# A change to a kernel

A Trainium2 kernel in raw Bass. Each change is traced through the code before it is run; then its result is given, and at the end why.

## The inputs

From the reference program:

~~~python
kernel_name = 'mk_prb_d1_jaxref_r8_b2efb3'
~~~

The reference program's inputs, by name, type and shape:

~~~text
L0_attn_x: float32 [8, 1024, 128]
L0_attn_ln_w: float32 [128]
L0_attn_ln_b: float32 [128]
L0_attn_W_in: float32 [772, 128]
L0_attn_conv_w: float32 [512, 4]
L0_attn_conv_b: float32 [512]
L0_attn_dt_bias: float32 [4]
L0_attn_A_log: float32 [4]
L0_attn_D: float32 [4]
L0_attn_rms_w: float32 [256]
L0_attn_W_out: float32 [128, 256]
L0_ffn_kernel_router_DE: float32 [128, 8]
L0_ffn_kernel_gating_EDF: float32 [8, 128, 256]
L0_ffn_kernel_up_EDF: float32 [8, 128, 256]
L0_ffn_kernel_down_EFD: float32 [8, 256, 128]
~~~

## The kernel

This version passes the check below. Parts that the changes do not touch are left out, as marked.

~~~python
from contextlib import ExitStack
import concourse.bass as bass
from concourse import mybir
F32 = mybir.dt.float32
F32R = mybir.dt.float32r
BF16 = mybir.dt.bfloat16
I32 = mybir.dt.int32
ALU = mybir.AluOpType
ACT = mybir.ActivationFunctionType
AX = mybir.AxisListType.X
P = 128
NB, SEQ, D = 8, 1024, 128
NT = NB * SEQ // P
NH, HD = 4, 64
DI = NH * HD
NS = 128
CONV = DI + 2 * NS
TAPS = 4
PADW = 4
SW = SEQ + PADW
GT = 512
GC = GT // P
NG = NB * SEQ // GT
SC = SEQ // P
NCT = CONV // P
NAT = NCT + DI // P
XT0, BT, CT, ZT0 = 0, 2, 3, 4
ORDER = (BT, CT, XT0, XT0 + 1, ZT0, ZT0 + 1)
HALO = TAPS - 1
E, F = 8, 256
K = 2
ROUTE = E + NH
PS = 2 * P
MP = K * NT * P // PS + E
ROW = D + 4
R = 4
EPS = 1e-5
EXP_FLOOR = -104.0
MASKED = -1.0e30
def program(nc, x, ln_w, ln_b, w_in_t, w_dt, conv_w, conv_b, dt_bias, a_log, d_skip, rms_w, w_out_t,
            router, gate_w, up_w, down_w, out):
    ctx = ExitStack()
    with ctx:
        def sb(name, shape, dt=F32):
            return ctx.enter_context(nc.sbuf_tensor(name, shape, dt))
        def sem(name):
            return ctx.enter_context(nc.semaphore(name))
        bank = [ctx.enter_context(nc.psum_tensor(f"bank{i}", [P, 512], F32)) for i in range(8)]
        slots_d = nc.dram_tensor("slots_d", (MP * PS, ROW), F32, kind="Internal").ap()
        moe_d = nc.dram_tensor("moe_d", (K * NT * P, D), F32, kind="Internal").ap()
        cs_d = nc.dram_tensor("cs_d", (2, NT * NH * P), F32, kind="Internal").ap()
        ncs_d = nc.dram_tensor("ncs_d", (2 * NH, NT, P), F32, kind="Internal").ap()
# ... lines 53 to 62 left out
        ident = sb("ident", [P, P])
# ... lines 64 to 93 left out
        b_sb = sb("b_sb", [P, 2, NS])
# ... lines 95 to 141 left out
        a_xn, a_tp, a_xt, a_xw, a_hi, a_lo, a_rt, a_rs = (sem(n) for n in (
            "a_xn", "a_tp", "a_xt", "a_xw", "a_hi", "a_lo", "a_rt", "a_rs"))
        a_exp, dabs, dexp, adt_done, cs_ps, cs_copied, e_done, dsub_done, csT_ps, csp_done = (sem(n) for n in (
            "a_exp", "dabs", "dexp", "adt_done", "cs_ps", "cs_copied", "e_done", "dsub_done", "csT_ps", "csp_done"))
        gap_done, gap_exp, oh_done, rank_ps, top2_done, top2_exp, dp_done, dp_exp, slots_done, eid_done = (
            sem(n) for n in ("gap_done", "gap_exp", "oh_done", "rank_ps", "top2_done", "top2_exp", "dp_done",
                             "dp_exp", "slots_done", "eid_done"))
        proj_ps, proj_done, halo_done, tap0_done, taps_done, silu_done, gate_silu = (sem(n) for n in (
            "proj_ps", "proj_done", "halo_done", "tap0_done", "taps_done", "silu_done", "gate_silu"))
        (dd_done, l_done, front_done, b_done, m_done, xdt_done, xde_done, mid_done, yo_done, y_done, keep_done,
         state_done, yt_done, skip_done, gate_done, sq_done, o_done, o_kept, row_done, xn_done) = (sem(n) for n in (
            "dd_done", "l_done", "front_done", "b_done", "m_done", "xdt_done", "xde_done", "mid_done", "yo_done",
            "y_done", "keep_done", "state_done", "yt_done", "skip_done", "gate_done", "sq_done", "o_done", "o_kept",
            "row_done", "xn_done"))
        (xt_done, xts_done, gu_done, silu_m, h_done, ht_done, hts_done, id_done, out_done, ym_done) = (
            sem(n) for n in ("xt_done", "xts_done", "gu_done", "silu_m", "h_done", "ht_done", "hts_done", "id_done",
                             "out_done", "ym_done"))
        ms_done, rms_sq, rms_done, resid_done, moe_sum, part_done, total_done = (sem(n) for n in (
            "ms_done", "rms_sq", "rms_done", "resid_done", "moe_sum", "part_done", "total_done"))
        def heads_b(t, n):
            return t[:, n, :].unsqueeze(2).broadcast_to([P, NH, HD])
        def by_head(t):
            return t.rearrange("p (h c) -> p h c", h=NH)
        def tile_ix(nn):
            return bass.ds(nn, 1)
        def heads_b2(t, nn):
            return t[:, tile_ix(nn), :].rearrange("p a h -> p (a h)").unsqueeze(2).broadcast_to([P, NH, HD])
        def store_sum(sp, k):
            sp.wait_ge(total_done, k + 1)
            o = (k % 2) * 3072
            sp.dma_start(out[:, 8 * k:8 * k + 8, :].rearrange("p t d -> p (t d)"), act[:, o:o + 1024])\
                .then_inc(st_sum[k % 2], 16)
        block = ctx.enter_context(nc.Block())
        def over_sequences(eng, body):
            body(0)
            with eng.Fori(1, NB - 1) as b:
                body(b)
            body(NB - 1)
        def over_pairs(eng, stages):
            lags = [lag for _, lag in stages]
            lo = 1 + -(-max(lags) // R)
            hi = (MP + min(lags)) // R
            def turn(m, checked):
                for r in range(R):
                    for fn, lag in stages:
                        if not checked or 0 <= m * R + r - lag < MP:
                            fn(m + (r - lag) // R, (r - lag) % R)
            for m in range(lo):
                turn(m, True)
            with eng.Fori(lo, hi) as m:
                turn(m, False)
            for m in range(hi, -(-(MP + max(lags)) // R)):
                turn(m, True)
        def is_first(m):
            return isinstance(m, int) and m <= 0
        def is_last(b):
            return isinstance(b, int) and b == NB - 1
        def group_act(g):
            return act[:, (g % 2) * NAT * GT:(g % 2 + 1) * NAT * GT].rearrange("p (t n) -> p t n", n=GT)
        def in_group(j):
            return slice((j % GC) * P, (j % GC + 1) * P)
        @block.sync
        def _(sp):
# ... lines 205 to 227 left out
            def dd_loads(b):
                for i in range(SC // 2):
                    if not (is_first(b) and i < 2):
                        sp.wait_ge(dd_done, b * SC + 2 * i - 2)
                    n = b * SC + 2 * i
                    sp.dma_start(dd_l[0:8, i % 2, :, :].bitcast(F32), ncs_d[:, bass.ds(n, 2), :])\
                        .then_inc(ld_dd[i % 2], 16)
                    sp.dma_start(dd_r[8:10, i % 2, :].bitcast(F32), cs_d[:, bass.ds(n * NH * P, 2 * NH * P)])\
                        .then_inc(ld_dd[i % 2], 16)
            over_sequences(sp, dd_loads)
            sp.wait_ge(gate_done, NT)
            sp.wait_ge(mid_done, NT)
            sp.dma_start(gu_sb.rearrange("p (e g f) -> p e g f", e=E, g=2)[:, :, 0, :],
                         gate_w.rearrange("e d f -> d e f")).then_inc(ld_moe_w, 16)
# ... lines 242 to 247 left out
            def slot_load(m, r):
                if not is_first(m):
                    sp.wait_ge(id_done, (m - 1) * R + r + 1)
                sp.dma_start(rows[:, r, :, :], slots_d[bass.ds((m * R + r) * PS, PS), :]
                             .rearrange("(p c) v -> p c v", c=2)).then_inc(ld_slot[r], 16)
# ... lines 253 to 272 left out
        def _(pool):
            n = [0]
            def chain(ins):
                n[0] += 1
                ins.then_inc(pool_chain, 1)
                pool.wait_ge(pool_chain, n[0])
# ... lines 279 to 301 left out
            chain(pool.iota(tokid, pattern=[[P, NT]], base=0, channel_multiplier=1))
            pool.tensor_copy(ident_b[:, :], ident[:, :]).then_inc(consts, 1)
            pool.wait_ge(norm_done, 2)
            pool.wait_ge(st_zero, 16 * 8)
            pool.wait_ge(slots_done, 1)
            def inputs_to_end(nn, u):
                pool.wait_ge(xdt_done, nn + 1)
                nc.gpsimd.tensor_tensor(by_head(xde[:, u, :]), by_head(xdt[:, u, :]), heads_b2(e_end, nn),
                                        ALU.mult).then_inc(xde_done, 1)
            def scatter(b, j):
                nn, r = b * SC + j, j % R
# ... lines 313 to 324 left out
                for c in range(K):
                    nc.gpsimd.indirect_dma_start(
                        out=slots_d, out_offset=bass.IndirectOffsetOnAxis(ap=slot_st[:, r, c:c + 1], axis=0),
                        in_=rows[:, r, c, :], in_offset=None).then_inc(scat[r], 16)
            def sequence(b):
                for j in range(SC):
                    nn = b * SC + j
                    if j:
                        pool.wait_ge(state_done, nn)
                        nc.gpsimd.tensor_tensor(by_head(state_k[:, :]), by_head(state[:, :]),
                                                heads_b2(e_tot, nn), ALU.mult).then_inc(keep_done, 1)
                    if not (is_last(b) and j == SC - 1):
                        inputs_to_end(nn + 1, (j + 1) % 2)
                    scatter(b, j)
            inputs_to_end(0, 0)
            over_sequences(pool, sequence)
            def moe_scatter(m, r):
                pool.wait_ge(id_done, m * R + r + 1)
                pool.wait_ge(ym_done, m * R + r + 1)
                pool.sem_inc(scatters, 1)
                for c in range(2):
                    nc.gpsimd.indirect_dma_start(
                        out=moe_d, out_offset=bass.IndirectOffsetOnAxis(ap=slot_st[:, r, c:c + 1], axis=0),
                        in_=ym[r][:, c * D:(c + 1) * D], in_offset=None,
                        bounds_check=K * NT * P - 1, oob_is_err=False).then_inc(st_moe[r], 16)
            over_pairs(pool, [(moe_scatter, 0)])
            for k in range(8):
# ... lines 352 to 356 left out
        def _(act_e):
            A = nc.scalar.activation
            n = [0]
            def chain(ins):
                n[0] += 1
                ins.then_inc(act_chain, 1)
                act_e.wait_ge(act_chain, n[0])
# ... lines 364 to 368 left out
            A(a_pos, alog_in, ACT.Exp).then_inc(a_exp, 1)
            A(w_hi[:, :], w_raw, ACT.Copy).then_inc(w_hi_done, 1)
            for i in range(2):
                A(wo_sb[:, i, :], wo_raw[:, i, :], ACT.Copy, scale=rms_c[:, i:i + 1]).then_inc(w_hi_done, 1)
            def group(it):
                for u in range(2):
                    g = it * 2 + u
                    act_e.wait_ge(a_tp, g + 1)
                    if not is_first(it):
                        act_e.wait_ge(a_rt, g - 1)
                        act_e.wait_ge(a_lo, g - 1)
                    A(xt_g[u], bank[u][:, :], ACT.Copy).then_inc(a_xt, 1)
                    A(xwf[u], bank[u][:, :], ACT.Identity, bias=lnb_c, scale=lnw_c).then_inc(a_xw, 1)
                    act_e.wait_ge(sq_q, 1)
                    act_e.wait_ge(a_xw, g + 1)
                    A(xw_hi[:, bass.ds(it * SW + PADW + u * GT, GT)], xwf[u], ACT.Copy).then_inc(a_hi, 1)
            group(0)
            with act_e.Fori(1, NB) as it:
# ... lines 387 to 403 left out
            act_e.wait_ge(eid_done, 1)
            def keep_proj(g6, i, par):
                act_e.wait_ge(proj_ps, g6 + i + 1)
                t = ORDER[i]
                A(proj[:, t, HALO:] if t < NCT else group_act(par)[:, t, :], bank[0][:, :], ACT.Copy)\
                    .then_inc(proj_done, 1)
            def tap0(g6, i, par):
                act_e.wait_ge(proj_done, g6 + i + 1)
                t = ORDER[i]
                A(group_act(par)[:, t, :], proj[:, t, HALO:], ACT.Identity, bias=cb_c[:, t:t + 1],
                  scale=taps[:, t, HALO:]).then_inc(tap0_done, 1)
            def halo(g, par):
                src = proj[:, :, GT:] if par else xw_hi[:, 0:HALO].bitcast(F32).unsqueeze(1).broadcast_to([P, NCT, HALO])
                A(proj[:, :, 0:HALO], src, ACT.Copy).then_inc(halo_done, 1)
                act_e.wait_ge(halo_done, g + 1)
            def silu(g, par):
                act_e.wait_ge(taps_done, (g + 1) * NCT * HALO)
                act_e.wait_ge(proj_done, (g + 1) * NAT)
                conv, gate = (act[:, (par * NAT + t) * GT:(par * NAT + t + n) * GT]
                              for t, n in ((0, NCT), (NCT, NAT - NCT)))
                A(conv, conv, ACT.Silu).then_inc(silu_done, 1)
                A(gate, gate, ACT.Silu).then_inc(gate_silu, 1)
            def decays(nn, u):
                act_e.wait_ge(dd_done, nn + 1)
                A(l_sb[:, u, :], bank[2][:, :], ACT.Exp).then_inc(l_done, 1)
            halo(0, 0)
            for i in range(NAT):
                keep_proj(0, i, 0)
                if i < NCT:
                    tap0(0, i, 0)
            silu(0, 0)
            decays(0, 0)
            def row(nn, r, uses):
                act_e.wait_ge(norm_done, 2)
                if uses is not None:
                    act_e.wait_ge(scat[r], 16 * K * uses)
                t = tile_ix(nn)
                A(rows[:, r, 0, 0:D], x_sb[:, t, :].rearrange("p a d -> p (a d)"), ACT.Identity,
                  bias=nmr1[:, t], scale=r1[:, t]).then_inc(xn_done, 1)
            def keep_out(nn):
                act_e.wait_ge(norm_done, 2)
                act_e.wait_ge(o_done, nn + 1)
                act_e.wait_ge(xn_done, nn + 1)
                A(x_sb[:, tile_ix(nn), :].rearrange("p a d -> p (a d)"), bank[7][:, 0:D], ACT.Copy)
                A(ssq[:, tile_ix(nn)], bank[7][:, D:D + 1], ACT.Copy).then_inc(o_kept, 1)
            def square(nn, u):
                act_e.wait_ge(gate_done, nn + 1)
                A(sq[:, u, :], yg[:, u, :], ACT.Square).then_inc(sq_done, 1)
            def sequence(b):
                first, last = is_first(b), is_last(b)
                for j in range(SC):
                    nn, q, g = b * SC + j, j % GC, j // GC
                    more = not (last and g == 1)
                    nxt, g6 = b * 2 + g + 1, (b * 2 + g + 1) * NAT
                    if not (last and j == SC - 1):
                        decays(nn + 1, (j + 1) % 2)
                    if more and q == 0:
                        halo(nxt, 1 - g)
                    if more and q < 3:
                        keep_proj(g6, 2 * q, 1 - g)
                    if more and q == 0:
                        tap0(g6, 0, 1 - g)
                    if more and q == 3:
                        silu(nxt, 1 - g)
                    if not (first and j < 4):
                        keep_out(nn - 4)
                    if not (first and j < 2):
                        square(nn - 2, j % 2)
                    if more and q == 1:
                        tap0(g6, 2, 1 - g)
                    row(nn, j % R, None if first and j < R else b * 2 + j // R)
                    if more and q < 3:
                        keep_proj(g6, 2 * q + 1, 1 - g)
                    if more and q < 2:
                        tap0(g6, 2 * q + 1, 1 - g)
            over_sequences(act_e, sequence)
            keep_out(NT - 4)
            keep_out(NT - 3)
            for n_ in (NT - 2, NT - 1):
                square(n_, n_ % 2)
            for n_ in (NT - 2, NT - 1):
                keep_out(n_)
            act_e.wait_ge(ms_done, 1)
            A(t_b, t_a, ACT.Sqrt).then_inc(rms_sq, 1)
            def silu_pair(m, r):
                act_e.wait_ge(gu_done, m * R + r + 1)
                for c in range(2):
                    a = A(l_sb[:, r % 2, c * F:(c + 1) * F], bank[2 + 2 * (r % 2) + c][:, 0:F], ACT.Silu)
                a.then_inc(silu_m, 1)
            def hidden_keep(m, r):
                act_e.wait_ge(ht_done, m * R + r + 1)
                A(ht[r % 2], bank[6 + r % 2][:, :], ACT.Copy).then_inc(hts_done, 1)
            over_pairs(act_e, [(silu_pair, 1), (hidden_keep, 2)])
            act_e.wait_ge(rms_done, 1)
            for k in range(8):
                act_e.wait_ge(ld_sum[k % 2], 48 * (k // 2 + 1))
                for i in range(8):
                    t, o = 8 * k + i, (k % 2) * 3072 + i * D
                    A(act[:, o:o + D], act[:, o:o + D], ACT.Identity, bias=nmr1[:, t:t + 1],
                      scale=r12[:, t:t + 1]).then_inc(resid_done, 1)
        @block.tensor
        def _(pe):
            mm = nc.tensor.matmul
            pe.wait_ge(lnb_done, 1)
            mm(bank[7][:, 0:NH], lnb_b[:, :], wdt_sb[:, :], start=True, stop=True).then_inc(dtb_ps, 1)
            pe.wait_ge(wdt_done, 1)
            pe.wait_ge(consts, 2)
            def group(it):
                for u in range(2):
                    g = it * 2 + u
                    for i in range(4):
                        pe.wait_ge(a_xn, g * 4 + i + 1)
                        if i == 0 and not is_first(it):
                            pe.wait_ge(a_xt, g - 1)
                            pe.wait_ge(a_xw, g - 1)
# ... lines 519 to 535 left out
            csf = cs_sb[:, :, :].rearrange("p t h -> p (t h)")
            nc.tensor.transpose(bank[6][:, 0:P], csf[:, 0:P], ident[:, :])
            nc.tensor.transpose(bank[6][:, P:2 * P], csf[:, P:2 * P], ident[:, :]).then_inc(csT_ps, 1)
            pe.wait_ge(oh_done, 1)
            ohf = oh_b.rearrange("p t e -> p (t e)")
# ... lines 541 to 544 left out
            for done in (a_hi, a_xt, a_xw, a_rs):
                pe.wait_ge(done, NG)
            pe.wait_ge(a_lo, NG)
            def project(b, half, g6, i):
                if not (isinstance(g6, int) and g6 + i < 1):
                    pe.wait_ge(proj_done, g6 + i)
                t = ORDER[i]
                c = slice(DI + t * P, DI + (t + 1) * P) if t < NCT else slice((t - NCT) * P, (t - NCT + 1) * P)
                for a, (w, v) in enumerate(((w_hi, xw_hi), (w_hi, xw_lo), (w_lo, xw_hi))):
                    m = mm(bank[0][:, :], w[:, c], v[:, bass.ds(b * SW + PADW + half * GT, GT)], start=(a == 0),
                           stop=(a == 2))
                m.then_inc(proj_ps, 1)
            def exponents(b, j):
                nn, pr, o = b * SC + j, (j // 2) % 2, j % 2
                pe.wait_ge(ld_dd[pr], 32 * (b * 2 + j // 4 + 1))
                if not (is_first(b) and j < 1):
                    pe.wait_ge(l_done, nn)
                mm(bank[2][:, :], dd_l[:, pr, o, :], dd_r[:, pr, o * NH * P:(o + 1) * NH * P], start=True, stop=False)
                mm(bank[2][:, :], ident_b[:, :], mask_b[:, :].unsqueeze(1).broadcast_to([P, NH, P]),
                   start=False, stop=True).then_inc(dd_done, 1)
            def front(b, j):
                if j % GC == 0:
                    pe.wait_ge(silu_done, b * 2 + j // GC + 1)
                ab, cs, fb = group_act(j // GC), in_group(j), bank[3 + j % 2]
                mm(fb[:, 0:P], ab[:, BT, cs], ab[:, CT, cs], start=True, stop=True)
                for i, t in enumerate((XT0, XT0 + 1, BT)):
                    tp = nc.tensor.transpose(fb[:, (i + 1) * P:(i + 2) * P], ab[:, t, cs], ident[:, :])
                tp.then_inc(front_done, 1)
            def middle(b, j):
                nn, u = b * SC + j, j % 2
                if is_first(b) and j < 1:
                    pe.wait_ge(m_done, 1)
                else:
                    pe.wait_ge(y_done, nn)
                pe.wait_ge(xde_done, nn + 1)
                for h in range(NH):
                    mm(bank[5][:, h * HD:(h + 1) * HD], m_sb[:, u, h * P:(h + 1) * P],
                       xdt[:, u, h * HD:(h + 1) * HD], start=True, stop=True)
                if j:
                    mm(bank[5][:, DI:2 * DI], group_act(j // GC)[:, CT, in_group(j)], state[:, :], start=True, stop=True)
                mm(bank[6][:, 0:DI], b_sb[:, u, :], xde[:, u, :], start=True, stop=True).then_inc(mid_done, 1)
            def turn_y(nn, u, early):
                pe.wait_ge(y_done, nn + 1)
                if not early:
                    pe.wait_ge(skip_done, nn)
                for c in range(2):
                    tp = nc.tensor.transpose(bank[1][:, c * P:(c + 1) * P], y_sb[:, u, c * P:(c + 1) * P], ident[:, :])
                tp.then_inc(yt_done, 1)
            def project_out(nn, u, early):
                pe.wait_ge(sq_done, nn + 1)
                if not early:
                    pe.wait_ge(o_kept, nn)
                for c in range(2):
                    mm(bank[7][:, 0:D], yg[:, u, c * P:(c + 1) * P], wo_sb[:, c, :], start=(c == 0), stop=(c == 1))
                for c in range(2):
                    m = mm(bank[7][:, D:D + 1], sq[:, u, c * P:(c + 1) * P], ones[:, 0:1], start=(c == 0),
                           stop=(c == 1))
                m.then_inc(o_done, 1)
            pe.wait_ge(e_done, 2)
            pe.wait_ge(csp_done, 4)
            for i in range(NAT):
                project(0, 0, 0, i)
            exponents(0, 0)
            front(0, 0)
            def sequence(b):
                first, last = is_first(b), is_last(b)
                for j in range(SC):
                    nn, q, g = b * SC + j, j % GC, j // GC
                    ahead = not (last and j == SC - 1)
                    more = not (last and g == 1) and q < 3
                    nxt = (b if g == 0 else b + 1), 1 - g, (b * 2 + g + 1) * NAT
                    if ahead:
                        exponents(b, j + 1)
                    if ahead and q < 3:
                        front(b, j + 1)
                    if more:
                        project(*nxt, 2 * q)
                    if not (first and j < 3):
                        project_out(nn - 3, (j - 3) % 2, first and j < 4)
                    middle(b, j)
                    if not (first and j < 1):
                        turn_y(nn - 1, (j - 1) % 2, first and j < 2)
                    if more:
                        project(*nxt, 2 * q + 1)
                    if ahead and q == 3:
                        front(b, j + 1)
            over_sequences(pe, sequence)
            project_out(NT - 3, (NT - 3) % 2, False)
            turn_y(NT - 1, (NT - 1) % 2, False)
            project_out(NT - 2, (NT - 2) % 2, False)
            project_out(NT - 1, (NT - 1) % 2, False)
            pe.wait_ge(o_kept, NT)
            pe.wait_ge(ld_moe_w, 48)
            def expert(m, r):
                return pe.value_load(eid[0:1, bass.ds(m * R + r, 1)], min_val=0, max_val=E - 1)
            def gate_up(m, r):
                ex = expert(m, r)
                pe.wait_ge(xts_done, m * R + r + 1)
                for c in range(2):
                    gu = mm(bank[2 + 2 * (r % 2) + c][:, :], xdt[:, r % 2, c * P:(c + 1) * P],
                            gu_sb[:, bass.ds(ex * (2 * F), 2 * F)], start=True, stop=True)
                gu.then_inc(gu_done, 1)
            def turn_x(m, r):
                pe.wait_ge(ld_slot[r], 16 * (m + 1))
                for c in range(2):
                    tp = nc.tensor.transpose(bank[0][:, c * P:(c + 1) * P], rows[:, r, c, 0:D], ident[:, :])
                tp.then_inc(xt_done, 1)
            def turn_h(m, r):
                pe.wait_ge(h_done, m * R + r + 1)
                for i in range(4):
                    tp = nc.tensor.transpose(bank[6 + r % 2][:, i * P:(i + 1) * P], m_sb[:, r % 2, i * P:(i + 1) * P],
                                             ident[:, :])
                tp.then_inc(ht_done, 1)
            def down(m, r):
                ex = expert(m, r)
                pe.wait_ge(hts_done, m * R + r + 1)
                if not (is_first(m) and r < 1):
                    pe.wait_ge(ym_done, m * R + r)
                for c in range(2):
                    for f in range(2):
                        o = mm(bank[1][:, c * D:(c + 1) * D], ht[r % 2][:, (2 * c + f) * P:(2 * c + f + 1) * P],
                               dn_sb[:, bass.ds(ex * (2 * D) + f * D, D)], start=(f == 0), stop=(f == 1))
                o.then_inc(out_done, 1)
            over_pairs(pe, [(gate_up, 1), (turn_x, 0), (turn_h, 2), (down, 3)])
        @block.vector
        def _(dve):
            V = nc.vector
            n = [0]
            def chain(ins):
                n[0] += 1
                ins.then_inc(dve_chain, 1)
                dve.wait_ge(dve_chain, n[0])
# ... lines 677 to 691 left out
            chain(V.tensor_scalar(var, var, 1.0 / D, None, ALU.mult))
            V.tensor_scalar(t_a, var, EPS, None, ALU.add).then_inc(var_done, 1)
            dve.wait_ge(sq_r1, 1)
            chain(V.reciprocal(r1, t_b))
            chain(V.tensor_tensor(t_b, r1, r1, ALU.mult))
            chain(V.tensor_tensor(t_b, t_b, var, ALU.mult))
            V.tensor_scalar(q_in, t_b, EPS, None, ALU.add).then_inc(q_done, 1)
            dve.wait_ge(sq_q, 1)
            chain(V.reciprocal(r12, sq2))
# ... lines 701 to 704 left out
            chain(V.memset(lnb_b[:, :], 1.0))
            V.tensor_scalar(lnb_b[:, :], lnb_b[:, :], lnb_c, None, ALU.mult).then_inc(lnb_done, 1)
            V.tensor_scalar(rdt_w[:, E:ROUTE], wdt_sb[:, :], lnw_c, None, ALU.mult).then_inc(wdt_done, 1)
            dve.wait_ge(a_exp, 1)
            chain(V.tensor_scalar(a_neg, a_pos, -1.0, None, ALU.mult))
# ... lines 710 to 714 left out
            for i in range(2):
                for a in range(2):
                    last = V.tensor_copy(dd_r[0:8, i, a * NH * P:(a + 1) * NH * P], ddr0[0:8, :])
            last.then_inc(wdve_done, 1)
            V.tensor_copy(rev, rev_i)
            V.tensor_copy(iota_f, iota_r)
# ... lines 721 to 723 left out
            def norm_group(it, u):
                g = it * 2 + u
                if not is_first(it):
                    dve.wait_ge(a_tp, g - 1)
                for i in range(4):
                    t = bass.ds(it * 8 + u * 4 + i, 1)
                    V.tensor_scalar(xn2[u][:, i * P:(i + 1) * P], x_sb[:, t, :].rearrange("p a d -> p (a d)"),
                                    nm[:, t], r12[:, t], ALU.add, ALU.mult).then_inc(a_xn, 1)
            def low_part(it, u):
                g = it * 2 + u
                dve.wait_ge(a_hi, g + 1)
                c = bass.ds(it * SW + PADW + u * GT, GT)
                V.tensor_tensor(xw_lo[:, c], xwf[u], xw_hi[:, c].bitcast(F32), ALU.subtract).then_inc(a_lo, 1)
                dve.wait_ge(a_rt, g + 1)
                V.tensor_copy(route_sb[:, bass.ds(g * 4, 4), :],
                              bank[4 + u][:, 0:4 * ROUTE].rearrange("p (t c) -> p t c", c=ROUTE)).then_inc(a_rs, 1)
# ... lines 740 to 746 left out
            low_part(NB - 1, 1)
            dve.wait_ge(a_rs, NG)
            def over_tok(c):
                return c.unsqueeze(1).broadcast_to([P, NT, NH])
# ... lines 751 to 772 left out
            chain(V.tensor_tensor(th[3], th[5], cs_sb[:, :, :], ALU.subtract))
            V.tensor_scalar(th[3], th[3], 0.0, None, ALU.min).then_inc(dsub_done, 1)
            dve.wait_ge(csT_ps, 1)
            tp = bank[6][:, 0:2 * P].rearrange("p (k l) -> p k l", k=2)
            hi, lo, nhi, nlo = (csp[:, i, :, :] for i in range(4))
            V.tensor_copy(hi, tp).then_inc(csp_done, 1)
            dve.wait_ge(csp_done, 1)
            V.tensor_tensor(lo, tp, hi.bitcast(F32), ALU.subtract).then_inc(csp_done, 1)
            dve.wait_ge(csp_done, 2)
            V.tensor_scalar(nhi, hi.bitcast(F32), -1.0, None, ALU.mult).then_inc(csp_done, 1)
            V.tensor_scalar(nlo, lo.bitcast(F32), -1.0, None, ALU.mult).then_inc(csp_done, 1)
            def over_e(c):
                return c.unsqueeze(2).broadcast_to([P, NT, E])
            def over_t(c):
                return c.unsqueeze(1).broadcast_to([P, NT, E])
# ... lines 788 to 790 left out
            chain(V.tensor_tensor(gap, lg, over_e(tv[0]), ALU.subtract))
            V.tensor_scalar(gap, gap, EXP_FLOOR, None, ALU.max).then_inc(gap_done, 1)
            dve.wait_ge(gap_done, 1)
            chain(V.scalar_tensor_tensor(out=pick, in0=gap, scalar=0.0, in1=over_t(rev), op0=ALU.is_ge,
# ... lines 795 to 822 left out
            chain(V.tensor_tensor(pos, pos, cnt, ALU.subtract))
            chain(V.tensor_scalar(cnt_i, incl[:, NT - 1, :], float(PS - 1), None, ALU.add))
            chain(V.tensor_scalar(cnt_i, cnt_i, PS.bit_length() - 1, None, ALU.arith_shift_right))
            chain(V.tensor_copy(ntl, cnt_i))
            chain(V.memset(base, 0.0))
            for e in range(1, E):
                chain(V.tensor_tensor(base[:, e:e + 1], base[:, e - 1:e], ntl[:, e - 1:e], ALU.add))
            chain(V.tensor_scalar(base_s, base, float(PS), None, ALU.mult))
            chain(V.tensor_tensor(pos, pos, over_t(base_s), ALU.add))
            for c, oh in enumerate((oh0, oh1)):
                chain(V.tensor_tensor(pick, oh, pos, ALU.mult))
                chain(V.tensor_reduce(tv[8], pick, AX, ALU.add))
                chain(V.tensor_copy(slot_i[:, :, c], tv[8]))
            dve.wait_ge(dp_exp, 1)
            chain(V.tensor_scalar(tv[8], tv[7], 1.0, None, ALU.add))
            chain(V.reciprocal(tv[9], tv[8]))
            chain(V.tensor_tensor(meta[:, :, 1, 1], tv[7], tv[9], ALU.mult))
            V.tensor_copy(meta[:, :, 0, 1], tv[9]).then_inc(slots_done, 1)
            chain(V.memset(eid_f[0:1, :], 0.0))
            for e in range(1, E):
                chain(V.scalar_tensor_tensor(out=eid_f[0:1, :], in0=iota_f[0:1, :], scalar=base[0:1, e:e + 1],
                                             in1=eid_f[0:1, :], op0=ALU.is_ge, op1=ALU.add))
            V.tensor_copy(eid[:, :], eid_f[0:1, :]).then_inc(eid_done, 1)
            dve.wait_ge(e_done, 3)
            def other_taps(g, i, par, ks=range(HALO)):
                t = ORDER[i]
                dve.wait_ge(tap0_done, g * NCT + i + 1)
                for k in ks:
                    if k:
                        dve.wait_ge(taps_done, (g * NCT + i) * HALO + k)
                    V.scalar_tensor_tensor(out=group_act(par)[:, t, :], in0=proj[:, t, k:k + GT],
                                           scalar=taps[:, t, k:k + 1], in1=group_act(par)[:, t, :],
                                           op0=ALU.mult, op1=ALU.add).then_inc(taps_done, 1)
            def by_token(b, j):
                nn, u = b * SC + j, j % 2
                fb = bank[3 + u]
                dve.wait_ge(front_done, nn + 1)
                V.tensor_tensor(by_head(xdt[:, u, :]), by_head(fb[:, P:P + DI]), heads_b2(dts, nn),
                                ALU.mult).then_inc(xdt_done, 1)
                V.tensor_copy(b_sb[:, u, :], fb[:, 3 * P:4 * P]).then_inc(b_done, 1)
                dve.wait_ge(l_done, nn + 1)
                V.tensor_tensor(m_sb[:, u, :].rearrange("p (h l) -> p h l", h=NH),
                                l_sb[:, u, :].rearrange("p (h l) -> p h l", h=NH),
                                fb[:, 0:P].unsqueeze(1).broadcast_to([P, NH, P]), ALU.mult).then_inc(m_done, 1)
            def outputs(b, j):
                nn, u, later = b * SC + j, j % 2, b * (SC - 1) + j
                dve.wait_ge(mid_done, nn + 1)
                if j:
                    if not (is_first(b) and j == 1):
                        dve.wait_ge(y_done, nn)
                    V.tensor_tensor(by_head(yo_sb[:, :]), by_head(bank[5][:, DI:2 * DI]), heads_b2(e_cs, nn),
                                    ALU.mult).then_inc(yo_done, 1)
                    dve.wait_ge(keep_done, later)
                    V.tensor_tensor(state[:, :], state_k[:, :], bank[6][:, 0:DI], ALU.add).then_inc(state_done, 1)
                    dve.wait_ge(yo_done, later)
                    V.tensor_tensor(y_sb[:, u, :], yo_sb[:, :], bank[5][:, 0:DI], ALU.add).then_inc(y_done, 1)
                else:
                    V.tensor_copy(state[:, :], bank[6][:, 0:DI]).then_inc(state_done, 1)
                    V.tensor_copy(y_sb[:, u, :], bank[5][:, 0:DI]).then_inc(y_done, 1)
            def skip_gate(nn, j, group):
                ab, cs, u = group_act(j // GC), in_group(j), j % 2
                dve.wait_ge(yt_done, nn + 1)
                if not (isinstance(nn, int) and nn < 1):
                    dve.wait_ge(gate_done, nn)
                for c in range(2):
                    sk = V.scalar_tensor_tensor(out=yd_sb[:, c * P:(c + 1) * P], in0=ab[:, XT0 + c, cs],
                                                scalar=ds_c[:, c:c + 1], in1=bank[1][:, c * P:(c + 1) * P],
                                                op0=ALU.mult, op1=ALU.add)
                sk.then_inc(skip_done, 1)
                dve.wait_ge(skip_done, nn + 1)
                if j % GC == 0:
                    dve.wait_ge(gate_silu, group + 1)
                V.tensor_tensor(yg[:, u, :].rearrange("p (c l) -> p c l", c=2),
                                yd_sb[:, :].rearrange("p (c l) -> p c l", c=2), ab[:, ZT0:ZT0 + 2, cs],
                                ALU.mult).then_inc(gate_done, 1)
            for i in range(NCT):
                other_taps(0, i, 0)
            by_token(0, 0)
            def sequence(b):
                first, last = is_first(b), is_last(b)
                for j in range(SC):
                    nn, q, g = b * SC + j, j % GC, j // GC
                    more = not (last and g == 1)
                    nxt = b * 2 + g + 1
                    if j:
                        outputs(b, j - 1)
                    elif not first:
                        outputs(b - 1, SC - 1)
                    if not (first and j < 2):
                        skip_gate(nn - 2, (j - 2) % SC, b * 2 + (j - 2) // GC)
                    if more and q == 1:
                        other_taps(nxt, 1, 1 - g)
                    if more and q == 2:
                        other_taps(nxt, 2, 1 - g, (2,))
                    if not (last and j == SC - 1):
                        by_token(b, j + 1)
                    if more and q == 0:
                        other_taps(nxt, 0, 1 - g)
                    if more and q == 1:
                        other_taps(nxt, 2, 1 - g, (0, 1))
                    if more and q == 2:
                        other_taps(nxt, 3, 1 - g)
            over_sequences(dve, sequence)
            outputs(NB - 1, SC - 1)
            skip_gate(NT - 2, SC - 2, NG - 1)
            skip_gate(NT - 1, SC - 1, NG - 1)
            dve.wait_ge(o_kept, NT)
            V.tensor_scalar(t_a, ssq, 1.0 / DI, EPS, ALU.mult, ALU.add).then_inc(ms_done, 1)
            dve.wait_ge(rms_sq, 1)
            chain(V.reciprocal(var, t_b))
            V.tensor_scalar(r12, r1, 1.0, None, ALU.add).then_inc(rms_done, 1)
            for r in range(R):
                dve.wait_ge(scat[r], 16 * K * NT // R)
            def x_keep(m, r):
                dve.wait_ge(xt_done, m * R + r + 1)
                V.tensor_copy(xdt[:, r % 2, :], bank[0][:, 0:PS]).then_inc(xts_done, 1)
            def destination(m, r):
                if not is_first(m):
                    dve.wait_ge(st_moe[r], 16 * 2 * m)
                V.tensor_copy(slot_st[:, r, :], rows[:, r, :, D]).then_inc(id_done, 1)
            def hidden(m, r):
                dve.wait_ge(silu_m, m * R + r + 1)
                for c in range(2):
                    h = V.scalar_tensor_tensor(out=m_sb[:, r % 2, c * F:(c + 1) * F],
                                               in0=l_sb[:, r % 2, c * F:(c + 1) * F],
                                               scalar=rows[:, r, c, D + 1:D + 2],
                                               in1=bank[2 + 2 * (r % 2) + c][:, F:2 * F], op0=ALU.mult, op1=ALU.mult)
                h.then_inc(h_done, 1)
            def y_keep(m, r):
                dve.wait_ge(out_done, m * R + r + 1)
                V.tensor_copy(ym[r], bank[1][:, 0:2 * D]).then_inc(ym_done, 1)
# ... lines 954 to 966 left out
def kernel(**inputs):
# ... lines 968 to 993 left out
    for name, v in arrays.items():
        v = np.ascontiguousarray(v)
        feeds[f"in_{name}"] = v
        args.append(nc.dram_tensor(f"in_{name}", v.shape, mybir.dt.from_np(v.dtype), kind="ExternalInput").ap())
    args.append(nc.dram_tensor("out_0", (P, NT, D), F32, kind="ExternalOutput").ap())
# ... lines 999 to 1003 left out
~~~

## The check

Each version is built for the chip and then run in the instruction-level simulator with its race detector on. The run must end, and the outputs must be finite and agree with the reference within bounds. A version can fail by a data race, a semaphore race, a deadlock, NaN or inf, wrong values, a read of memory that it has not written, or a refusal by the build. The simulator fills memory that was never written with NaN and refuses most reads of bytes that still belong to an earlier tile. The race detector takes semaphore waits and drains, with what follows from them, as order. Queue order serves between TensorE's matmuls and transposes, except in the row-tile case below; on another engine it does not order a compute instruction's write after an earlier compute instruction's read, whatever the distance. It also counts as data races, when nothing orders them, two engines on one PSUM bank and 32-partition quadrant, reads included; two matmuls from different row tiles of one tiling mode into one bank and quadrant; and two Pool instructions in which different Q7 cores both read or both write the same 16 partitions, the cores being counted from each operand's start partition. A wait on an engine's compute instruction covers its earlier compute instructions. Most reads of SBUF or PSUM bytes last written under another tensor's name are refused, padding included.

## Change 1, to the kernel above

~~~diff
--- before.py
+++ after.py
@@ -148,9 +148,9 @@
                              "dp_exp", "slots_done", "eid_done"))
         proj_ps, proj_done, halo_done, tap0_done, taps_done, silu_done, gate_silu = (sem(n) for n in (
             "proj_ps", "proj_done", "halo_done", "tap0_done", "taps_done", "silu_done", "gate_silu"))
-        (dd_done, l_done, front_done, b_done, m_done, xdt_done, xde_done, mid_done, yo_done, y_done, keep_done,
+        (dd_done, l_done, front_done, bt_done, b_done, m_done, xdt_done, xde_done, mid_done, yo_done, y_done, keep_done,
          state_done, yt_done, skip_done, gate_done, sq_done, o_done, o_kept, row_done, xn_done) = (sem(n) for n in (
-            "dd_done", "l_done", "front_done", "b_done", "m_done", "xdt_done", "xde_done", "mid_done", "yo_done",
+            "dd_done", "l_done", "front_done", "bt_done", "b_done", "m_done", "xdt_done", "xde_done", "mid_done", "yo_done",
             "y_done", "keep_done", "state_done", "yt_done", "skip_done", "gate_done", "sq_done", "o_done", "o_kept",
             "row_done", "xn_done"))
         (xt_done, xts_done, gu_done, silu_m, h_done, ht_done, hts_done, id_done, out_done, ym_done) = (
@@ -426,6 +426,9 @@
             def decays(nn, u):
                 act_e.wait_ge(dd_done, nn + 1)
                 A(l_sb[:, u, :], bank[2][:, :], ACT.Exp).then_inc(l_done, 1)
+            def keep_b(nn, u):
+                act_e.wait_ge(bt_done, nn + 1)
+                A(b_sb[:, u, :], bank[7][:, 2 * P:3 * P], ACT.Copy).then_inc(b_done, 1)
             halo(0, 0)
             for i in range(NAT):
                 keep_proj(0, i, 0)
@@ -433,6 +436,7 @@
                     tap0(0, i, 0)
             silu(0, 0)
             decays(0, 0)
+            keep_b(0, 0)
             def row(nn, r, uses):
                 act_e.wait_ge(norm_done, 2)
                 if uses is not None:
@@ -455,8 +459,12 @@
                     nn, q, g = b * SC + j, j % GC, j // GC
                     more = not (last and g == 1)
                     nxt, g6 = b * 2 + g + 1, (b * 2 + g + 1) * NAT
+                    if not (first and j < 4):
+                        keep_out(nn - 4)
                     if not (last and j == SC - 1):
                         decays(nn + 1, (j + 1) % 2)
+                        if q < 3:
+                            keep_b(nn + 1, (j + 1) % 2)
                     if more and q == 0:
                         halo(nxt, 1 - g)
                     if more and q < 3:
@@ -465,8 +473,6 @@
                         tap0(g6, 0, 1 - g)
                     if more and q == 3:
                         silu(nxt, 1 - g)
-                    if not (first and j < 4):
-                        keep_out(nn - 4)
                     if not (first and j < 2):
                         square(nn - 2, j % 2)
                     if more and q == 1:
@@ -476,6 +482,8 @@
                         keep_proj(g6, 2 * q + 1, 1 - g)
                     if more and q < 2:
                         tap0(g6, 2 * q + 1, 1 - g)
+                    if q == 3 and not (last and j == SC - 1):
+                        keep_b(nn + 1, (j + 1) % 2)
             over_sequences(act_e, sequence)
             keep_out(NT - 4)
             keep_out(NT - 3)
@@ -567,9 +575,12 @@
                     pe.wait_ge(silu_done, b * 2 + j // GC + 1)
                 ab, cs, fb = group_act(j // GC), in_group(j), bank[3 + j % 2]
                 mm(fb[:, 0:P], ab[:, BT, cs], ab[:, CT, cs], start=True, stop=True)
-                for i, t in enumerate((XT0, XT0 + 1, BT)):
+                for i, t in enumerate((XT0, XT0 + 1)):
                     tp = nc.tensor.transpose(fb[:, (i + 1) * P:(i + 2) * P], ab[:, t, cs], ident[:, :])
                 tp.then_inc(front_done, 1)
+                if not (is_first(b) and j < 5):
+                    pe.wait_ge(o_kept, b * SC + j - 4)
+                nc.tensor.transpose(bank[7][:, 2 * P:3 * P], ab[:, BT, cs], ident[:, :]).then_inc(bt_done, 1)
             def middle(b, j):
                 nn, u = b * SC + j, j % 2
                 if is_first(b) and j < 1:
@@ -577,6 +588,7 @@
                 else:
                     pe.wait_ge(y_done, nn)
                 pe.wait_ge(xde_done, nn + 1)
+                pe.wait_ge(b_done, nn + 1)
                 for h in range(NH):
                     mm(bank[5][:, h * HD:(h + 1) * HD], m_sb[:, u, h * P:(h + 1) * P],
                        xdt[:, u, h * HD:(h + 1) * HD], start=True, stop=True)
@@ -590,10 +602,11 @@
                 for c in range(2):
                     tp = nc.tensor.transpose(bank[1][:, c * P:(c + 1) * P], y_sb[:, u, c * P:(c + 1) * P], ident[:, :])
                 tp.then_inc(yt_done, 1)
-            def project_out(nn, u, early):
+            def project_out(nn, u, early, kept_b):
                 pe.wait_ge(sq_done, nn + 1)
                 if not early:
                     pe.wait_ge(o_kept, nn)
+                pe.wait_ge(b_done, kept_b)
                 for c in range(2):
                     mm(bank[7][:, 0:D], yg[:, u, c * P:(c + 1) * P], wo_sb[:, c, :], start=(c == 0), stop=(c == 1))
                 for c in range(2):
@@ -620,7 +633,7 @@
                     if more:
                         project(*nxt, 2 * q)
                     if not (first and j < 3):
-                        project_out(nn - 3, (j - 3) % 2, first and j < 4)
+                        project_out(nn - 3, (j - 3) % 2, first and j < 4, nn + (2 if ahead and q < 3 else 1))
                     middle(b, j)
                     if not (first and j < 1):
                         turn_y(nn - 1, (j - 1) % 2, first and j < 2)
@@ -629,10 +642,10 @@
                     if ahead and q == 3:
                         front(b, j + 1)
             over_sequences(pe, sequence)
-            project_out(NT - 3, (NT - 3) % 2, False)
+            project_out(NT - 3, (NT - 3) % 2, False, NT)
             turn_y(NT - 1, (NT - 1) % 2, False)
-            project_out(NT - 2, (NT - 2) % 2, False)
-            project_out(NT - 1, (NT - 1) % 2, False)
+            project_out(NT - 2, (NT - 2) % 2, False, NT)
+            project_out(NT - 1, (NT - 1) % 2, False, NT)
             pe.wait_ge(o_kept, NT)
             pe.wait_ge(ld_moe_w, 48)
             def expert(m, r):
@@ -844,22 +857,24 @@
                                              in1=eid_f[0:1, :], op0=ALU.is_ge, op1=ALU.add))
             V.tensor_copy(eid[:, :], eid_f[0:1, :]).then_inc(eid_done, 1)
             dve.wait_ge(e_done, 3)
-            def other_taps(g, i, par, ks=range(HALO)):
-                t = ORDER[i]
-                dve.wait_ge(tap0_done, g * NCT + i + 1)
-                for k in ks:
+            def other_taps(g, par, lo, hi):
+                for n_ in range(lo, hi):
+                    i, k = divmod(n_, HALO)
+                    t = ORDER[i]
                     if k:
-                        dve.wait_ge(taps_done, (g * NCT + i) * HALO + k)
+                        dve.wait_ge(taps_done, g * NCT * HALO + n_)
+                    else:
+                        dve.wait_ge(tap0_done, g * NCT + i + 1)
                     V.scalar_tensor_tensor(out=group_act(par)[:, t, :], in0=proj[:, t, k:k + GT],
                                            scalar=taps[:, t, k:k + 1], in1=group_act(par)[:, t, :],
                                            op0=ALU.mult, op1=ALU.add).then_inc(taps_done, 1)
-            def by_token(b, j):
+            def by_token(b, j, fill):
                 nn, u = b * SC + j, j % 2
                 fb = bank[3 + u]
                 dve.wait_ge(front_done, nn + 1)
                 V.tensor_tensor(by_head(xdt[:, u, :]), by_head(fb[:, P:P + DI]), heads_b2(dts, nn),
                                 ALU.mult).then_inc(xdt_done, 1)
-                V.tensor_copy(b_sb[:, u, :], fb[:, 3 * P:4 * P]).then_inc(b_done, 1)
+                fill()
                 dve.wait_ge(l_done, nn + 1)
                 V.tensor_tensor(m_sb[:, u, :].rearrange("p (h l) -> p h l", h=NH),
                                 l_sb[:, u, :].rearrange("p (h l) -> p h l", h=NH),
@@ -879,8 +894,8 @@
                 else:
                     V.tensor_copy(state[:, :], bank[6][:, 0:DI]).then_inc(state_done, 1)
                     V.tensor_copy(y_sb[:, u, :], bank[5][:, 0:DI]).then_inc(y_done, 1)
-            def skip_gate(nn, j, group):
-                ab, cs, u = group_act(j // GC), in_group(j), j % 2
+            def skip(nn, j):
+                ab, cs = group_act(j // GC), in_group(j)
                 dve.wait_ge(yt_done, nn + 1)
                 if not (isinstance(nn, int) and nn < 1):
                     dve.wait_ge(gate_done, nn)
@@ -889,43 +904,45 @@
                                                 scalar=ds_c[:, c:c + 1], in1=bank[1][:, c * P:(c + 1) * P],
                                                 op0=ALU.mult, op1=ALU.add)
                 sk.then_inc(skip_done, 1)
+            def gate(nn, j, group):
+                ab, cs, u = group_act(j // GC), in_group(j), j % 2
                 dve.wait_ge(skip_done, nn + 1)
                 if j % GC == 0:
                     dve.wait_ge(gate_silu, group + 1)
                 V.tensor_tensor(yg[:, u, :].rearrange("p (c l) -> p c l", c=2),
                                 yd_sb[:, :].rearrange("p (c l) -> p c l", c=2), ab[:, ZT0:ZT0 + 2, cs],
                                 ALU.mult).then_inc(gate_done, 1)
-            for i in range(NCT):
-                other_taps(0, i, 0)
-            by_token(0, 0)
+            FILL = (((0, 0), (0, 0), (0, 1), (1, 3)),
+                    ((3, 4), (4, 5), (5, 6), (6, 7)),
+                    ((7, 8), (8, 9), (9, 10), (10, 12)),
+                    ((0, 0),) * 4)
+            other_taps(0, 0, 0, NCT * HALO)
+            by_token(0, 0, lambda: None)
             def sequence(b):
                 first, last = is_first(b), is_last(b)
                 for j in range(SC):
                     nn, q, g = b * SC + j, j % GC, j // GC
-                    more = not (last and g == 1)
-                    nxt = b * 2 + g + 1
+                    def fill(place):
+                        if not (last and g == 1):
+                            other_taps(b * 2 + g + 1, 1 - g, *FILL[q][place])
                     if j:
                         outputs(b, j - 1)
                     elif not first:
                         outputs(b - 1, SC - 1)
                     if not (first and j < 2):
-                        skip_gate(nn - 2, (j - 2) % SC, b * 2 + (j - 2) // GC)
-                    if more and q == 1:
-                        other_taps(nxt, 1, 1 - g)
-                    if more and q == 2:
-                        other_taps(nxt, 2, 1 - g, (2,))
+                        skip(nn - 2, (j - 2) % SC)
+                    fill(0)
+                    if not (first and j < 2):
+                        gate(nn - 2, (j - 2) % SC, b * 2 + (j - 2) // GC)
+                    fill(1)
                     if not (last and j == SC - 1):
-                        by_token(b, j + 1)
-                    if more and q == 0:
-                        other_taps(nxt, 0, 1 - g)
-                    if more and q == 1:
-                        other_taps(nxt, 2, 1 - g, (0, 1))
-                    if more and q == 2:
-                        other_taps(nxt, 3, 1 - g)
+                        by_token(b, j + 1, lambda: fill(2))
+                    fill(3)
             over_sequences(dve, sequence)
             outputs(NB - 1, SC - 1)
-            skip_gate(NT - 2, SC - 2, NG - 1)
-            skip_gate(NT - 1, SC - 1, NG - 1)
+            for n_ in (NT - 2, NT - 1):
+                skip(n_, n_ % SC)
+                gate(n_, n_ % SC, NG - 1)
             dve.wait_ge(o_kept, NT)
             V.tensor_scalar(t_a, ssq, 1.0 / DI, EPS, ALU.mult, ALU.add).then_inc(ms_done, 1)
             dve.wait_ge(rms_sq, 1)
~~~

### Trace

1. Hunks in order.
 - Semaphore lists: `bt_done` is added.
 - ACT: `keep_b` copies `bank[7][:, 256:384]` to `b_sb` and increments `b_done`. It is called once in the prologue after `decays(0, 0)`, then per tile after `decays`, or at the end of the turn when q == 3. `keep_out(nn - 4)` moves to the top of the turn.
 - PE `front`: the B transpose moves from bank 3/4 to bank 7, with an `o_kept` wait unless first and j < 5, and increments `bt_done`.
 - PE `middle`: adds a `b_done` wait. `project_out`: adds `b_done >= kept_b`.
 - DVE: `other_taps` is renumbered 0..11 and split by `FILL`; the `b_sb` copy is removed; `skip_gate` becomes `skip` and `gate`.

2. Legality of new operands. ACT reads PSUM fp32 [128,128] and writes SBUF `b_sb`; the transpose writes 128 fp32 columns at 256, inside a 512-column bank. `project_out` uses columns 0..128, so the bytes are disjoint. Both are legal.

3. Do the accumulate bits suffer? The transpose in bank 7 may clear them. Each `project_out` group is two adjacent matmuls with start on the first, and no transpose is issued between them on PE. The Trainium skill's PSUM page says that a start clears bits, not data, so a pending `project_out` result survives T(nn+1), the transpose for tile nn+1. Closed.

4. Steady state of bank 7, q < 3, say nn = 13. PE issues T(14) after `o_kept >= 10`, which is `keep_out(9)`. ACT's turn 13 begins with `keep_out(9)`, and `keep_b(13)` came in turn 12, so both reads are covered. ACT's `keep_b(14)` waits `bt_done >= 15`. `project_out(10)` waits `b_done >= 15`, which is `keep_b(14)`. Ordered both ways.

5. Does q == 3 collide, say nn = 11? PE issues `project_out(8)` (after `b_done >= 12` and `o_kept >= 8`), `middle(11)`, `turn_y(10)`, then T(12) with `o_kept >= 8`. That wait does not cover `keep_out(8)`. On ACT, turn 11 ends with `keep_b(12)`, which waits `bt_done >= 13`, and only then does turn 12 start with `keep_out(8)`. So that read follows T(12). The next writer, T(13), waits `o_kept >= 9`, which is `keep_out(8)`. Closed by ACT's program order plus the `bt_done` wait.

6. The first trips, where `if not (is_first(b) and j < 5)` drops the wait.
 - T(0): `front(0, 0)` first waits `silu_done >= 1`. ACT's silu waits `taps_done >= 12`, and those taps follow all early DVE work, so earlier readers of bank 7, on either engine, are covered.
 - T(1): PE turn 0 is `exponents(0, 1)`, then `front(0, 1)`. Waits before T(1) are `ld_dd[0] >= 32` and `l_done >= 1`. In `front(0, 1)`, j % 4 is 1, so there is no silu wait, and j < 5, so there is no `o_kept` wait.
 - ACT's prologue is `decays(0, 0)` (`l_done` = 1), then `keep_b(0, 0)`, which reads `bank[7][:, 256:384]` and makes `b_done` = 1.
 Question: what makes T(1) follow `keep_b(0)`? `l_done >= 1` is met before `keep_b(0)`. The first `b_done` wait on PE is `middle(0, 0)`, issued after T(1).

7. Other routes to that order. The prologue's `project` calls wait at most `proj_done >= 5`. In turn 0, `project(*nxt, 0)` waits `proj_done >= 6`, but it follows `front(0, 1)` and its target is an ACT copy before `keep_b(0)` anyway. `ld_dd[0]` is met by the first DMA pair, which depends on no ACT read of bank 7. Nothing on PE before T(1) waits for `keep_b(0)`. T(1) writes the very columns `keep_b(0)` reads, in the same bank and quadrants, on two engines. The access pair is unordered.

8. Are T(2) to T(4) open as well? T(2) must follow `keep_b(1)`. In turn 0 PE issues `project(*nxt, 1)` with `proj_done >= 7`; the seventh is ACT's `keep_proj(6, 0)`, after `keep_b(1)` in turn 0. Covered. T(3): turn 1's `project(*nxt, 3)` waits `proj_done >= 9`, after `keep_b(2)`. Covered. T(4): `project_out(0)` at nn = 3 waits `b_done >= 4`. Covered. Only the first pair is open.

9. `b_sb` reuse: `keep_b(nn+1)` overwrites the slot that `middle(nn-1)` read. T(nn+1) is issued after `middle(nn-1)`, and the `bt_done` wait covers it. `middle(nn)` waits `b_done >= nn+1`. For the b_done wait dropped with the DVE copy, no other user is printed.

10. Bank 3/4 reuse: `front(nn+1)` follows `middle(nn-1)`, which waited `y_done >= nn-1`; that is `outputs(nn-2)` in DVE turn nn-1, after `by_token(nn-1)`. Ordered. Tile 0 uses `m_done >= 1`.

11. Taps. `FILL` covers 0..1, 1..3, 3..7, 7..9, 9..10, 10..12, that is all 12 by q == 2, and ACT's silu comes at q == 3. For k > 0 the wait is `g*12 + n_`, exactly the previous tap. tap0 index 1 arrives at the end of ACT's q = 0 turn and is needed at DVE's q = 1; index 3 arrives at the end of q = 1 and is needed at q = 2. No cycle appears.

12. Could the moved `keep_out` deadlock? `keep_out(nn-4)` needs `project_out(nn-4)` from PE turn nn-1, which needs at most `keep_b(nn)` from ACT turn nn-1 when that turn has q < 3, or `keep_b(nn-1)` and `keep_out(nn-5)` when q == 3. At q == 3, `keep_b(nn+1)` needs `front(nn+1)` with its silu wait, and silu is earlier in that ACT turn. No loop. The tail calls use `b_done >= NT` = 64, which tile 63's copy reaches.

13. Weighing. Parts of group, kernel and scatter are left out but do not decide bank 7 between T(0) and T(1). The steady-state protocol holds; the startup gap between `keep_b(0)` and T(1) has no semaphore path. An ordering-based detector reports it whatever the actual timing, and it comes before any wrong value could be compared. The forecast is a data race on bank 7 in the first turn.

Verdict before the run: it fails with a data race (chance of passing: 6 in 100).

### Result

The version failed with a data race.

~~~text
PsumBankConflict: PSUM bank conflict (core 0): PE WRITE(bank7) and the earlier Activation READ(bank7) both use PSUM bank 7, partitions 0-31, and nothing orders them: the earlier instruction is Activation instruction #76 and engine PE is only synchronized with Activation instructions through #75.
Prior Instruction I-1216 : ACT Activation wait:S[bt_done]>=1 out=[dt.float32@b_sb_set:[[256, 128], [1, 128]]] in=[dt.float32@bank7_set+256:[[512, 128], [1, 128]], 0, 1, 0] func=ActivationFunctionType.Copy  update:S[b_done]++1
Current Instruction I-2289 :  PE Matmult out=[dt.float32@bank7_set+256:[[512, 128], [1, 128]]] in=[dt.float32@ident_set:[[128, 128], [1, 128]], dt.float32@act_set+1152:[[6144, 128], [1, 128]]] start_tensor_calc=True stop_tensor_calc=True is_transpose=True tile_size=(128, 128) tile_position=(0, 0)  update:S[bt_done]++1
~~~

## Trying a fix

Steps 6 and 7 found this fault: the Activation READ #76 is `keep_b(0, 0)`, the PE WRITE(bank7) is T(1), and PE is synchronized only through #75. Every `front` after tile 0 needs `b_done` at its own tile number before its bank 7 transpose.

~~~diff
--- before.py
+++ after.py
@@ -581,4 +581,6 @@
                 if not (is_first(b) and j < 5):
                     pe.wait_ge(o_kept, b * SC + j - 4)
+                if not (is_first(b) and j < 1):
+                    pe.wait_ge(b_done, b * SC + j)
                 nc.tensor.transpose(bank[7][:, 2 * P:3 * P], ab[:, BT, cs], ident[:, :]).then_inc(bt_done, 1)
             def middle(b, j):
~~~

T(1) now waits `b_done >= 1`, the increment of `keep_b(0, 0)`; T(nn+1) waits for `keep_b(nn)`. The risk is a cycle, but that copy belongs to ACT turn nn-1, also at q == 3, and needs only T(nn) and other work of earlier PE turns. `b_done` has one writer and PE adds no semaphore. The remaining doubt is a second fault behind this one, in the split taps or in left-out lines; passing is likely. Chance of passing: 89 in 100.

The patched version passed the check.

The run confirms that the one added wait closes the reported race and that no further fault showed; the patched version was not run on a chip. It cures the fault and keeps the change, giving up only the overlap with `keep_b(0, 0)` of tile 1's transpose and of `project(*nxt, 0)`, which PE issues behind it. "Every `front` after tile 0 needs `b_done`" is false: only tile 1 needed it, and a wait for j == 1 of the first sequence would do.

## Why change 1 failed

The deciding rule is in the message and the check: two engines on one PSUM bank and quadrant need an order. Before the change this transpose went to `bank[3 + j % 2]`, so tiles 0 and 1 used different banks, and tile 2 came back to tile 0's bank only after `middle(0, 0)` had waited `m_done >= 1`. The Trainium skill's PSUM page calls overlapping accesses a hardware error that also returns wrong data, so a chip has the hazard; whether the timings overlap there was not run.

The trace in hindsight. Steps 6 and 7 decided it, and both hold. Step 9 is false in "the b_done wait dropped with the DVE copy": the diff removes no `b_done` wait, only the copy and its `.then_inc(b_done, 1)`, and adds two waits on PE. Step 8 holds in the code: `proj_done >= 7`, `proj_done >= 9` and `b_done >= 4` cover tiles 2 to 4. The passing run does not test that alone, since the patched version waits on `b_done` for those tiles too. The steady state of steps 4 and 5, which the failing run did not reach, passed in the patched version, with the added wait there too. The trace named no second fault, and none showed. What step 7 says of `ld_dd[0]` rests partly on left-out lines of SP and of the work before its DMAs; the message bears out its conclusion, since PE is synchronized with ACT only through #75.

To carry over. When a double-buffered transpose is moved into one shared PSUM region, check the startup trips that skip the reuse wait: the second write needs an order after the first copy out, for example by a wait on that copy or on a later compute instruction of its engine; a wait on the instruction before the copy does not give it.
